# A change to a kernel

A Trainium2 kernel in raw Bass. Each change is traced through the code before it is run; then its result is given, and at the end why.

## The inputs

From the reference program:

~~~python
kernel_name = 'mk_seq_preln_d1_jaxref_r4_bfeaa9'
_drawn_inputs = setup_inputs
def setup_inputs(seed: int=0):
    np.random.seed(seed)
    _w = jnp.asarray
    def _L0_attn_setup():
        import jax, jax.numpy as jnp
        import numpy as np
        from jax import lax
        DIM = 256
        B, N = (4, 1024)
        def _rmsnorm(x, gamma):
            scale = jnp.asarray(x.shape[-1], x.dtype) ** 0.5
            norm = jnp.sqrt(jnp.sum(x * x, axis=-1, keepdims=True))
            return x / jnp.maximum(norm, 1e-12) * scale * gamma
        key = jax.random.key(seed)
        k1, k2 = jax.random.split(key)
        x = jax.random.normal(k1, (B, N, DIM), dtype=jnp.float32)
        w_qkva = jax.random.normal(k2, (3 * DIM, DIM), dtype=jnp.float32) * DIM ** (-0.5)
        gamma = jnp.ones((DIM,), dtype=jnp.float32)
        return {'x': x, 'w_qkva': w_qkva, 'gamma': gamma}
    _L0_attn_in = _L0_attn_setup()
    def _L0_ffn_setup():
        import jax, jax.numpy as jnp
        import numpy as np
        D_MODEL = 256
        HIDDEN = 1024
        NUM_ROUTED = 7
        TOP_K = 2
        def _swiglu(x_flat, wg, wu, wd):
            g = jnp.einsum('nd,edh->enh', x_flat, wg)
            u = jnp.einsum('nd,edh->enh', x_flat, wu)
            h = jax.nn.silu(g) * u
            return jnp.einsum('enh,ehd->end', h, wd)
        key = jax.random.key(seed)
        ks = jax.random.split(key, 8)
        s = 0.02
        return {'x': jax.random.normal(ks[0], (4, 512, D_MODEL), jnp.float32), 'router_w': jax.random.normal(ks[1], (NUM_ROUTED, D_MODEL), jnp.float32) * s, 'w_gate': jax.random.normal(ks[2], (NUM_ROUTED, D_MODEL, HIDDEN), jnp.float32) * s, 'w_up': jax.random.normal(ks[3], (NUM_ROUTED, D_MODEL, HIDDEN), jnp.float32) * s, 'w_down': jax.random.normal(ks[4], (NUM_ROUTED, HIDDEN, D_MODEL), jnp.float32) * s, 'sw_gate': jax.random.normal(ks[5], (1, D_MODEL, HIDDEN), jnp.float32) * s, 'sw_up': jax.random.normal(ks[6], (1, D_MODEL, HIDDEN), jnp.float32) * s, 'sw_down': jax.random.normal(ks[7], (1, HIDDEN, D_MODEL), jnp.float32) * s}
    _L0_ffn_in = _L0_ffn_setup()
    _d = {'L0_attn_x': _L0_attn_in['x'], 'L0_attn_w_qkva': _L0_attn_in['w_qkva'], 'L0_attn_gamma': _L0_attn_in['gamma'], 'L0_ffn_router_w': _L0_ffn_in['router_w'], 'L0_ffn_w_gate': _L0_ffn_in['w_gate'], 'L0_ffn_w_up': _L0_ffn_in['w_up'], 'L0_ffn_w_down': _L0_ffn_in['w_down'], 'L0_ffn_sw_gate': _L0_ffn_in['sw_gate'], 'L0_ffn_sw_up': _L0_ffn_in['sw_up'], 'L0_ffn_sw_down': _L0_ffn_in['sw_down']}
    _x0 = _d['L0_attn_x']
    _d['L0_attn_x'] = jax.random.normal(jax.random.fold_in(jax.random.key(seed), 1), (4, 1024, 256), dtype=_x0.dtype)
    del _x0
    return _d
def setup_inputs(seed=0):
    import zlib
    import numpy as np
    out = dict(_drawn_inputs(seed))
    spreads = {'L0_attn_gamma': (1.0, 0.2)}
    factors = {'L0_ffn_router_w': 4.691,
     'L0_ffn_w_gate': 3.991,
     'L0_ffn_w_up': 3.944,
     'L0_ffn_w_down': 3.948,
     'L0_ffn_sw_gate': 2.85,
     'L0_ffn_sw_up': 2.817,
     'L0_ffn_sw_down': 2.818}
    for name, (base, spread) in spreads.items():
        noise = np.random.default_rng([zlib.crc32(name.encode()), seed]).standard_normal(out[name].shape)
        drawn = base * np.exp(spread * noise) if base else spread * noise
        out[name] = jnp.asarray(drawn.astype(out[name].dtype))
    for name, factor in factors.items():
        out[name] = (out[name] * factor).astype(out[name].dtype)
    return out
~~~

## The kernel

This version passes the check below. Parts that the changes do not touch are left out, as marked.

~~~python
from contextlib import ExitStack
import concourse.bass as bass
from concourse import mybir
F32 = mybir.dt.float32
F32R = mybir.dt.float32r
I32 = mybir.dt.int32
ALU = mybir.AluOpType
ACT = mybir.ActivationFunctionType
AX_X = mybir.AxisListType.X
P = 128
SLOT = 256
EPS = 1e-5
TINY2 = 1e-24
LOWEST = -3.0e38
def preln_scan_moe_kernel(nc, x, w_qkva, gamma, router_w, w_gate, w_up, w_down,
                          sw_gate, sw_up, sw_down, out):
    B, S, D = x.shape
    E, _, H = w_gate.shape
    N = B * S
    TILES = N // P
    BT = S // P
    CH = 512
    CT = CH // P
    KD = D // P
    JH = H // P
    EP = 8
    TOP = 2
    ST = SLOT // P
    SHARED = N // SLOT
    SA = SHARED // 2
    SBN = SHARED - SA
    ROUTED = (TOP * N + E * (SLOT - 1)) // SLOT
    ROUTED += ROUTED % 2
    THR = N // SLOT
    ZEROS = 4
    PAIRS = JH // 2
    WPART = KD * H
# ... lines 38 to 40 left out
    z_dram = nc.dram_tensor("z_rows", [N, D], F32).ap()
    sorted_dram = nc.dram_tensor("sorted_rows", [ROUTED * SLOT, D], F32).ap()
    y_dram = nc.dram_tensor("expert_rows", [ROUTED * SLOT, D], F32).ap()
    BK = 32
    NBK = P // BK
    LD = 16 * NBK
    def piece_of(dram, slot, a):
        v = dram.rearrange("(s b j) (a c) -> s a j b c", b=SLOT // BK, j=BK, a=NBK)
        return v[bass.ds(slot, 1), a].rearrange("s j b c -> (s j) b c")
    def rows_of(dram, slot):
        return dram.rearrange("(s t p) d -> s p t d", p=P, t=ST)[bass.ds(slot, 1)].rearrange(
            "a p t d -> p (a t) d")
    with ExitStack() as ctx:
        base = [(nc.sbuf_base + 31) // 32 * 32]
        def place(name, shape, dtype=F32, at=None):
            free = 4
            for n in shape[1:]:
                free *= n
            if at is None:
                at = base[0]
                base[0] += (free + 31) // 32 * 32
            return nc.alloc_sbuf_tensor_at(name, shape, dtype, offset=at), at
        def sb(name, shape, dtype=F32, at=None):
            return place(name, shape, dtype, at)[0]
        resid = sb("resid", [P, TILES, D])
        raw = sb("raw", [P, 3, WPART])
        w_hi, w_lo, w_at = [], [], []
        for b in range(2):
# ... lines 69 to 71 left out
            w_lo.append(sb(f"w_lo{b}", [P, 3, WPART], F32R))
        h_hi, h_at = place("h_hi", [P, JH, SLOT], F32R)
        h_lo = sb("h_lo", [P, JH, SLOT], F32R)
        xs_hi, xs_at = place("xs_hi", [P, 2, KD, SLOT], F32R)
        xs_lo = sb("xs_lo", [P, 2, KD, SLOT], F32R)
        x_rows, rows_at = place("x_rows", [P, 2, SLOT // BK, KD * BK])
        y_rows = sb("y_rows", [P, 2, ST, D])
        silu = sb("silu", [P, 2, 2, SLOT])
        h32 = sb("h32", [P, 2, 2, SLOT])
        z_all = sb("z_all", [P, TILES, D], at=w_at[1])
        hT_at = w_at[1] + 4 * TILES * D
        hT_hi = sb("hT_hi", [P, 2, KD, CH], F32R, at=hT_at)
        hT_lo = sb("hT_lo", [P, 2, KD, CH], F32R, at=hT_at + 8 * KD * CH)
        a_sb = sb("a_sb", [P, 2, KD, CH], at=h_at)
        y_sb = sb("y_sb", [P, 2, KD, CH], at=h_at + 8 * KD * CH)
        w_nat = sb("w_nat", [P, 3 * KD, D], at=h_at)
        wT_32 = sb("wT_32", [P, KD, 3 * D], at=h_at + 8 * KD * CH)
        wT_hi = sb("wT_hi", [P, KD, 3 * D], F32R, at=rows_at + 8 * ST * D)
        wT_lo = sb("wT_lo", [P, KD, 3 * D], F32R, at=rows_at + 8 * ST * D + 12 * KD * D)
        zT = [sb("zT", [P, KD, CH], at=xs_at)] * (TILES // CT - 3) + [
            sb("zT_5", [P, KD, CH], at=hT_at + 8 * KD * CH), sb("zT_6", [P, KD, CH], at=hT_at),
            sb("zT_7", [P, KD, CH], at=hT_at + 4 * KD * CH)]
        incl = sb("incl", [P, EP, TILES], at=hT_at + 8 * KD * CH)
        cmp = sb("cmp", [P, EP, THR], at=hT_at + 8 * KD * CH + 1024)
        owner_c = sb("owner_c", [1, ROUTED, E], at=hT_at + 8 * KD * CH + 2048)
        GR = 8
        got = sb("got", [P, GR, TOP, D], at=w_at[0])
        ident = sb("ident", [P, P])
        below = sb("below", [P, P])
        ones = sb("ones", [P, P])
        zeros = sb("zeros", [P, D])
        eps = sb("eps", [P, CT])
        power = sb("power", [P, CT])
        r_nat = sb("r_nat", [E, D])
        rT = sb("rT", [P, KD, EP])
        g_nat = sb("g_nat", [KD, P])
        gT = sb("gT", [P, KD])
        stats1 = sb("stats1", [P, CT, 6])
        stats2 = sb("stats2", [P, CT, 6])
        mv1 = sb("mv1", [P, TILES, 2])
        mv2 = sb("mv2", [P, TILES, 2])
        scale1 = sb("scale1", [P, TILES])
        bias1 = sb("bias1", [P, TILES])
        scale2 = sb("scale2", [P, TILES])
        bias2 = sb("bias2", [P, TILES])
        p_var, p_rstd, p_len = (sb(n, [P, CT]) for n in ("p_var", "p_rstd", "p_len"))
        state = sb("state", [P, KD])
        iota_i = sb("iota_i", [P, 64], I32)
        iota_f = sb("iota_f", [P, 64])
        DESC, SLOTS, THRS = iota_f[:, 0:EP], iota_f[0:1, EP:EP + ROUTED], iota_f[:, 48:48 + THR]
        assert EP + ROUTED <= 48 and THR <= 16
        logits = sb("logits", [P, TILES, EP])
        first = sb("first", [P, TOP, TILES, EP])
        tmp = sb("tmp", [P, TILES, EP])
        count = sb("count", [P, EP, TILES])
# ... lines 127 to 139 left out
        ps = ctx.enter_context(nc.psum_tensor("ps", [P, 8, 512], F32))
        def sem(name):
            return ctx.enter_context(nc.semaphore(name))
        NC = N // CH
        x_in = [sem(f"x_in{g}") for g in range(NC)]
        small_in = sem("small_in")
        raw_in = [sem(f"raw_in{k}") for k in range(3)]
        consts = sem("consts")
        pool_step = sem("pool_step")
        dve_step = sem("dve_step")
        warm = sem("warm")
        prep = sem("prep")
        prep_done = sem("prep_done")
        wT_split = sem("wT_split")
        mv1_ready, mv2_ready = sem("mv1_ready"), sem("mv2_ready")
        scaled1 = sem("scaled1")
        h_ready1 = sem("h_ready1")
        hT_psum = sem("hT_psum")
        hT_rounded = sem("hT_rounded")
        hT_split = sem("hT_split")
        a_psum, kv_psum, q_psum = sem("a_psum"), sem("kv_psum"), sem("q_psum")
        a_ready = sem("a_ready")
        y_ready = sem("y_ready")
        o_ready = sem("o_ready")
# ... lines 164 to 188 left out
        gated = sem("gated")
        hhi_ready = sem("hhi_ready")
        h_ready = sem("h_ready")
        down_psum = sem("down_psum")
        down_free = sem("down_free")
        y_out = [sem("y_out0"), sem("y_out1")]
        got_in = [sem(f"got_in{k}") for k in range(GR)]
        mixed = sem("mixed")
        outs = sem("outs")
        POOL_LO = (0, 2)
        NB0 = SA + ROUTED
        def place_of(j, p):
            return j * ST + (p % ST + p // ST * (TILES // 2))
        block = ctx.enter_context(nc.Block())
        def raw_rows(gate, up, down):
            return (gate.rearrange("(p k) h -> p k h", p=P), up.rearrange("(p k) h -> p k h", p=P),
                    down.rearrange("(j p) d -> p j d", p=P))
        raw_v = [raw[:, 0, :].rearrange("p (k h) -> p k h", k=KD),
                 raw[:, 1, :].rearrange("p (k h) -> p k h", k=KD),
                 raw[:, 2, :].rearrange("p (j d) -> p j d", j=JH)]
        @block.sync
        def _(sp):
            for g in range(NC):
                sp.dma_start(resid[:, g * CT:(g + 1) * CT, :], x_t[:, g * CT:(g + 1) * CT, :]
                             ).then_inc(x_in[g], 16)
                if g == 0:
                    sp.wait_ge(small_in, 48)
            def load_x(n, slot, dram, par, at):
                sp.wait_ge(xT_psum, n + 1)
                for a in range(NBK):
                    sp.dma_start(x_rows[a * BK:(a + 1) * BK, par, :, :], piece_of(dram, slot, a)
                                 ).then_inc(x_ld[par], 16)
# ... lines 221 to 223 left out
            def store_z(g):
                sp.wait_ge(z_ready, g + 1)
                sp.dma_start(z_v[g], z_all[:, g * CT:(g + 1) * CT, :]).then_inc(z_out[g], 16)
            sp.wait_ge(zeros_made, 1)
            rows = sorted_dram.rearrange("(z k p) d -> z p k d", p=P, z=ZEROS)
# ... lines 229 to 237 left out
            def load_w(sources, m):
                for k, src in enumerate(sources):
                    sp.wait_ge(wlo_ready[k], m)
                    sp.dma_start(raw_v[k], src).then_inc(raw_in[k], 16)
            def load_expert(r, m):
                e = sp.value_load(owner[0:1, bass.ds(r, 1)], min_val=0, max_val=E - 1)
                def of(w):
                    return w[bass.ds(e, 1)].rearrange("a r c -> (a r) c")
                load_w(raw_rows(of(w_gate), of(w_up), of(w_down)), m)
# ... lines 247 to 267 left out
            def store(j):
                sp.wait_ge(mixed, j * (2 * TOP * ST) + 2 * TOP * ST)
                for half in range(2):
                    if half:
                        sp.wait_ge(down_free, j + (NB0 + 2))
                    t0 = j * ST + half * (TILES // 2)
                    sp.dma_start(out_t[:, bass.ds(t0, ST), :], resid[:, bass.ds(t0, ST), :]
                                 ).then_inc(outs, 16)
# ... lines 276 to 286 left out
        def _(pool):
            made = [0]
            def own(ins):
                made[0] += 1
                ins.then_inc(pool_step, 1)
            def step(ins):
                own(ins)
                pool.wait_ge(pool_step, made[0])
            own(pool.memset(ident[:, :], 0.0))
            own(pool.memset(below[:, :], 1.0))
            own(pool.memset(ones[:, :], 1.0))
            own(pool.memset(eps[:, :], EPS))
            own(pool.memset(power[:, :], -0.5))
            own(pool.iota(iota_i[:, 0:EP], pattern=[[-1, EP]], base=EP, channel_multiplier=0))
            own(pool.iota(iota_i[:, EP:48], pattern=[[1, 48 - EP]], base=0, channel_multiplier=0))
            own(pool.iota(iota_i[:, 48:64], pattern=[[SLOT, 16]], base=0, channel_multiplier=0))
            pool.wait_ge(pool_step, made[0])
            pool.affine_select(out=ident[:, :], in_=ident[:, :], compare_op=ALU.not_equal, fill=1.0,
                               base=0, pattern=[[-1, P]], channel_multiplier=1).then_inc(consts, 1)
            pool.affine_select(out=below[:, :], in_=below[:, :], compare_op=ALU.is_gt, fill=0.0,
                               base=0, pattern=[[1, P]], channel_multiplier=-1).then_inc(consts, 1)
            pool.tensor_copy(iota_f[:, :], iota_i[:, :]).then_inc(consts, 1)
            def inv_sqrt(out, a):
                step(pool.tensor_tensor(out, a, power[:, :], ALU.pow))
            def scales1(g):
                ts = slice(g * CT, (g + 1) * CT)
                pool.wait_ge(mv1_ready, g + 1)
                var, mean = mv1[:, ts, 1], mv1[:, ts, 0]
                step(pool.tensor_tensor(p_var[:, :], var, eps[:, :], ALU.add))
                inv_sqrt(p_rstd[:, :], p_var[:, :])
                step(pool.tensor_tensor(p_len[:, :], var, p_rstd[:, :], ALU.mult))
                step(pool.tensor_tensor(p_len[:, :], p_len[:, :], p_rstd[:, :], ALU.mult))
                step(pool.tensor_scalar(p_len[:, :], p_len[:, :], float(D), TINY2, ALU.mult, ALU.max))
                inv_sqrt(p_var[:, :], p_len[:, :])
                step(pool.tensor_tensor(p_var[:, :], p_var[:, :], p_rstd[:, :], ALU.mult))
                step(pool.tensor_scalar(scale1[:, ts], p_var[:, :], float(D) ** 0.5, None, ALU.mult))
                step(pool.tensor_tensor(p_len[:, :], mean, scale1[:, ts], ALU.mult))
                pool.tensor_scalar(bias1[:, ts], p_len[:, :], -1.0, None, ALU.mult
                                   ).then_inc(scaled1, 1)
                pool.wait_ge(scaled1, g + 1)
            def scales2(g):
                ts = slice(g * CT, (g + 1) * CT)
                pool.wait_ge(mv2_ready, g + 1)
                step(pool.tensor_tensor(p_var[:, :], mv2[:, ts, 1], eps[:, :], ALU.add))
                inv_sqrt(scale2[:, ts], p_var[:, :])
                step(pool.tensor_tensor(p_len[:, :], mv2[:, ts, 0], scale2[:, ts], ALU.mult))
                pool.tensor_scalar(bias2[:, ts], p_len[:, :], -1.0, None, ALU.mult
                                   ).then_inc(scaled2, 1)
                pool.wait_ge(scaled2, g + 1)
            def split_lo(k, m, buf):
                pool.wait_ge(whi_ready[k], m + 1)
                pool.tensor_tensor(w_lo[buf][:, k, :], raw[:, k, :], w_hi[buf][:, k, :].bitcast(F32),
                                   ALU.subtract).then_inc(wlo_ready[k], 1)
            pool.wait_ge(pool_step, made[0])
            for g in range(4):
# ... lines 342 to 353 left out
            for t in range(TILES):
                for k in range(TOP):
                    pool.indirect_dma_start(
                        sorted_dram, bass.IndirectOffsetOnAxis(ap=pos[:, k, t:t + 1], axis=0),
                        z_all[:, t, :], None, bounds_check=ROUTED * SLOT - 1).then_inc(scat, 16)
            for k in POOL_LO:
                split_lo(k, 1, 1)
# ... lines 361 to 366 left out
            for i in range(TILES // GR):
                for r in range(GR):
                    t = place_of(i * 2 + r // (2 * ST), r % (2 * ST))
                    if i:
                        j = (i - 1) * 2 + r // (2 * ST)
                        pool.wait_ge(mixed, 2 * TOP * ST * j + 2 * ST + r % (2 * ST) + 1)
                    for k in range(TOP):
                        pool.indirect_dma_start(
                            got[:, r, k, :], None, y_dram,
                            bass.IndirectOffsetOnAxis(ap=pos[:, k, t:t + 1], axis=0),
                            bounds_check=ROUTED * SLOT - 1).then_inc(got_in[r], 16)
        @block.scalar
        def _(act):
            for k, (dst, src) in enumerate((
                    (w_nat[:, :, :], w_qkva.rearrange("(e p) d -> p e d", p=P)),
                    (g_nat[:, :], gamma.rearrange("(k p) -> k p", p=P)),
                    (r_nat[:, :], router_w))):
                act.dma_start(dst, src).then_inc(small_in, 16)
            def h_rows(g):
                act.wait_ge(scaled1, g + 1)
                for t in range(g * CT, (g + 1) * CT):
                    last = act.activation(z_all[:, t, :], resid[:, t, :], ACT.Identity,
                                          scale=scale1[:, t:t + 1], bias=bias1[:, t:t + 1])
                last.then_inc(h_ready1, 1)
            act.wait_ge(consts, 3)
            act.activation(gT[:, :], ones[:, 0:KD], ACT.Sigmoid).then_inc(warm, 1)
            h_rows(0)
            act.wait_ge(prep, 1)
            act.wait_ge(warm, 1)
            act.activation(gT[:, :], ps[:, 6, 0:KD], ACT.Copy).then_inc(prep_done, 1)
            act.activation(rT[:, :, 0:E], ps[:, 7, 0:KD * E].rearrange("p (k e) -> p k e", k=KD),
                           ACT.Copy).then_inc(prep_done, 1)
            act.wait_ge(prep_done, 1)
            for k in range(KD):
                act.activation(wT_32[:, k, :].rearrange("p (a n) -> p a n", a=2),
                               ps[:, 2 * k:2 * k + 2, 0:3 * P], ACT.Copy,
                               scale=gT[:, k:k + 1]).then_inc(prep_done, 1)
            act.wait_ge(prep_done, 2 + KD)
            act.activation(wT_hi[:, :, :], wT_32[:, :, :], ACT.Copy).then_inc(prep_done, 1)
            def x_hi(n, par):
                act.wait_ge(xT_psum, n + 3)
                act.activation(xs_hi[:, par, :, :], ps[:, 6, :].rearrange("p (k n) -> p k n", k=KD),
                               ACT.Copy).then_inc(xhi_ready, 1)
            def z_rows(g):
                act.wait_ge(scaled2, g + 1)
                for t in range(g * CT, (g + 1) * CT):
                    last = act.activation(z_all[:, t, :], resid[:, t, :], ACT.Identity,
                                          scale=scale2[:, t:t + 1], bias=bias2[:, t:t + 1])
                last.then_inc(z_ready, 1)
            def h_hi_part(g):
                act.wait_ge(hT_psum, g + 1)
                if g >= 2:
                    act.wait_ge(q_psum, g - 1)
                act.activation(hT_hi[:, g % 2, :, :], ps[:, 0:2, :], ACT.Copy
                               ).then_inc(hT_rounded, 1)
            def zT_copy(g, bank):
                act.wait_ge(zT_psum, g + 1)
                if g >= 1:
                    act.wait_ge(lg_psum, g)
                act.activation(zT[g][:, :, :], ps[:, bank:bank + 2, :], ACT.Copy).then_inc(zT_ready, 1)
            h_hi_part(0)
            h_rows(1)
            for g in range(NC):
# ... lines 430 to 432 left out
                at = 2 + 2 * (g % 2)
                act.activation(a_sb[:, g % 2, :, :], ps[:, at:at + 2, :], ACT.Sigmoid
                               ).then_inc(a_ready, 1)
                if g + 2 < NC:
# ... lines 437 to 449 left out
            zT_copy(NC - 2, 4)
            def slot(n, u, r=None, m=None, load=None, last=False, between=()):
                for p in range(PAIRS):
                    q = n * PAIRS + p
# ... lines 454 to 466 left out
                if m is not None:
                    act.wait_ge(raw_in[2], load)
                    act.activation(w_hi[u][:, 2, :], raw[:, 2, :], ACT.Copy).then_inc(whi_ready[2], 1)
                if r is not None:
                    act.wait_ge(down_psum, n + 2)
# ... lines 472 to 478 left out
            act.wait_ge(gap_ready, 1)
            act.activation(mix_w[:, 0, :], gap[:, :], ACT.Sigmoid).then_inc(mix_ready, 1)
            act.activation(mix_w[:, 1, :], gap[:, :], ACT.Sigmoid, scale=-1.0).then_inc(mix_ready, 1)
            with act.Fori(1, SA // 2 - 1) as i:
                for u in range(2):
# ... lines 484 to 491 left out
            with act.Fori(0, SBN // 2 - 1) as i:
                for u in range(2):
                    slot(i * 2 + (NB0 + u), u)
            slot(NB0 + SBN - 2, 0)
            slot(NB0 + SBN - 1, 1, last=True)
        @block.tensor
        def _(pe):
            pe.wait_ge(consts, 3)
            pe.wait_ge(small_in, 48)
            pe.transpose(ps[:, 6, 0:KD], g_nat[:, :], ident[0:KD, 0:KD])
            for k in range(KD):
                pe.transpose(ps[:, 7, k * E:k * E + E], r_nat[:, k * P:(k + 1) * P], ident[0:E, 0:E])
            for k in range(KD):
                for e in range(3 * KD):
                    last = pe.transpose(ps[:, 2 * k + e // 3, (e % 3) * P:(e % 3 + 1) * P],
                                        w_nat[:, e, k * P:(k + 1) * P], ident[:, :])
            last.then_inc(prep, 1)
            pe.wait_ge(prep_done, 2 + KD)
            def turn(g, bank, signal):
                for kd in range(KD):
                    for k in range(CT):
                        last = pe.transpose(ps[:, bank + kd, k * P:(k + 1) * P],
                                            z_all[:, g * CT + k, kd * P:(kd + 1) * P], ident[:, :])
                last.then_inc(signal, 1)
            def turn_h(g):
                pe.wait_ge(h_ready1, g + 1)
                if g >= 1:
                    pe.wait_ge(hT_split, g)
                if g >= 4:
                    pe.wait_ge(lg_ready, g - 3)
                turn(g, 0, hT_psum)
            def turn_z(g, bank):
                pe.wait_ge(z_ready, g + 1)
                if g >= 1:
                    pe.wait_ge(lg_ready, g)
                turn(g, bank, zT_psum)
            def route(g, bank):
                pe.wait_ge(zT_ready, g + 1)
                if g >= 1:
                    pe.wait_ge(lg_ready, g)
                for k in range(CT):
                    for kd in range(KD):
                        last = pe.matmul(ps[:, bank, k * EP:k * EP + E],
                                         zT[g][:, kd, k * P:(k + 1) * P], rT[:, kd, 0:E],
                                         start=kd == 0, stop=kd == KD - 1)
                last.then_inc(lg_psum, 1)
            def project(g, part, bank, signal):
                c = g % 2
                for e in range(KD):
                    at = (part * KD + e) * P
                    terms = [(w, h, kd) for kd in range(KD)
                             for w, h in ((wT_hi, hT_hi), (wT_hi, hT_lo), (wT_lo, hT_hi))]
                    for i, (w, h, kd) in enumerate(terms):
                        last = pe.matmul(ps[:, bank + e, :], w[:, kd, at:at + P], h[:, c, kd, :],
                                         start=i == 0, stop=i == len(terms) - 1)
                last.then_inc(signal, 1)
            def turn_back(g, bank):
                pe.wait_ge(o_ready, g + 1)
                if g >= 1:
                    pe.wait_ge(res_ready, g)
                for k in range(CT):
                    for e in range(KD):
                        at = (k % 2) * D + e * P
                        last = pe.transpose(ps[:, bank + k // 2, at:at + P],
                                            y_sb[:, g % 2, e, k * P:(k + 1) * P], ident[:, :])
                last.then_inc(o_psum, 1)
            turn_h(0)
            pe.wait_ge(wT_split, 1)
            for g in range(NC):
                one = 2 + 2 * (g % 2)
                two = 6 - one
                pe.wait_ge(hT_split, g + 1)
                if g >= 1:
                    pe.wait_ge(y_ready, g)
                project(g, 2, one, a_psum)
                if g >= 1:
                    turn_back(g - 1, 6)
                if g >= 3:
                    route(g - 3, 0)
                if g >= 1:
                    pe.wait_ge(o_ready, g)
                project(g, 1, two, kv_psum)
                if g + 1 < NC:
                    turn_h(g + 1)
                pe.wait_ge(a_ready, g + 1)
                project(g, 0, one, q_psum)
                if g >= 2:
                    pe.wait_ge(hT_split, min(g + 2, NC))
                    turn_z(g - 2, 0)
            route(NC - 3, 0)
            turn_back(NC - 1, 2)
            turn_z(NC - 2, 4)
            pe.wait_ge(lg_ready, NC - 2)
            def last_route():
                pe.wait_ge(res_ready, NC)
                route(NC - 2, 7)
            def last_turn():
                pe.wait_ge(zT_ready, NC - 1)
                turn_z(NC - 1, 4)
            def ranks():
                pe.wait_ge(hot, 1)
                flat = tmp[:, :, :].rearrange("p t e -> p (t e)")
                pe.matmul(ps[:, 7, 0:TILES * EP], below[:, :], flat, start=True, stop=True)
                pe.matmul(ps[:, 7, TILES * EP:2 * TILES * EP], ones[:, :], flat, start=True, stop=True
                          ).then_inc(pre_psum, 1)
            def slot(n, u, buf, m=None, between=()):
                pe.wait_ge(x_split, n + 1)
                if m is not None:
# ... lines 600 to 602 left out
                for p in range(PAIRS):
                    q = n * PAIRS + p
                    pe.wait_ge(gated, q + 1)
                    for j in (2 * p, 2 * p + 1):
                        for part in range(2):
# ... lines 608 to 611 left out
                            for i, (w, xx, kd) in enumerate(terms):
                                last = pe.matmul(o, w[:, part, at[kd]:at[kd] + P], xx[:, u, kd, :],
                                                 start=i == 0, stop=i == len(terms) - 1)
                    last.then_inc(gu_psum, 1)
                    if p in between:
                        between[p]()
# ... lines 618 to 622 left out
                for p in range(PAIRS):
                    pe.wait_ge(h_ready, n * PAIRS + (p + 3))
                    for j in (2 * p, 2 * p + 1):
                        for t in range(ST):
                            terms = ((h_hi, hi), (h_hi, lo), (h_lo, hi))
                            for i, (hh, w) in enumerate(terms):
                                last = pe.matmul(ps[:, 4 + t, 0:D], hh[:, j, t * P:(t + 1) * P],
                                                 w[:, 2, j * D:(j + 1) * D],
                                                 start=j == 0 and i == 0,
                                                 stop=j == JH - 1 and i == len(terms) - 1)
                last.then_inc(down_psum, 1)
            for k in range(3):
                pe.wait_ge(wlo_ready[k], 1)
# ... lines 636 to 649 left out
        def _(dve):
# ... lines 651 to 653 left out
            def step(ins):
                made[0] += 1
                ins.then_inc(dve_step, 1)
                dve.wait_ge(dve_step, made[0])
# ... lines 658 to 660 left out
            step(dve.memset(keep[:, :, 0:1], 0.0))
            def statistics(g, stats, mv, signal):
                if g >= 1:
                    dve.wait_ge(signal, g)
                for k in range(CT):
                    last = dve.bn_stats(stats[:, k, :], resid[:, g * CT + k, :])
                step(last)
                for k in range(CT):
                    last = dve.bn_aggr(mv[:, g * CT + k, :], stats[:, k, :])
                last.then_inc(signal, 1)
            def statistics1(g):
                dve.wait_ge(x_in[g], 16)
                statistics(g, stats1, mv1, mv1_ready)
            def h_lo_part(g):
                dve.wait_ge(hT_rounded, g + 1)
                dve.tensor_tensor(hT_lo[:, g % 2, :, :], ps[:, 0:2, :],
                                  hT_hi[:, g % 2, :, :].bitcast(F32), ALU.subtract
                                  ).then_inc(hT_split, 1)
            def residual(g, bank=6):
                dve.wait_ge(o_psum, g + 1)
                rows = resid[:, g * CT:(g + 1) * CT, :]
                dve.tensor_tensor(rows, ps[:, bank:bank + 2, :].rearrange("p b (k d) -> p (b k) d", d=D), rows,
                                  ALU.add).then_inc(res_ready, 1)
                dve.wait_ge(res_ready, g + 1)
                statistics(g, stats2, mv2, mv2_ready)
            def take_logits(g, bank):
                dve.wait_ge(lg_psum, g + 1)
                dve.tensor_copy(logits[:, g * CT:(g + 1) * CT, 0:E],
                                ps[:, bank, 0:CT * EP].rearrange("p (k e) -> p k e", e=EP)[:, :, 0:E]
                                ).then_inc(lg_ready, 1)
            def scan(g):
# ... lines 692 to 696 left out
                for e in range(KD):
                    last = dve.tensor_tensor_scan(y_sb[:, c, e, :], a_sb[:, c, e, :], ps[:, kv + e, :],
                                                  state[:, e:e + 1] if c else 0.0, ALU.mult, ALU.add)
                last.then_inc(y_ready, 1)
                dve.wait_ge(y_ready, g + 1)
                if c == 0:
                    step(dve.tensor_copy(state[:, :], y_sb[:, c, :, CH - 1]))
            def times_q(g):
                c, q = g % 2, 2 + 2 * (g % 2)
                dve.wait_ge(q_psum, g + 1)
                dve.tensor_tensor(y_sb[:, c, :, :], ps[:, q:q + 2, :], y_sb[:, c, :, :], ALU.mult
                                  ).then_inc(o_ready, 1)
            def turn_x(n, par, nth):
                dve.wait_ge(x_ld[par], nth)
                for k in range(KD):
                    last = dve.transpose(ps[:, 6, k * SLOT:(k + 1) * SLOT].rearrange("p (b j) -> p b j", j=BK),
                                         x_rows[:, par, :, :].rearrange("p b (i k) -> p k b i", k=KD)[:, k])
                last.then_inc(xT_psum, 1)
            def x_lo(n, par):
                dve.wait_ge(xhi_ready, n + 1)
                dve.tensor_tensor(xs_lo[:, par, :, :], ps[:, 6, :].rearrange("p (k n) -> p k n", k=KD),
                                  xs_hi[:, par, :, :].bitcast(F32), ALU.subtract).then_inc(x_split, 1)
            statistics1(0)
            statistics1(1)
            dve.wait_ge(prep_done, 3 + KD)
            dve.tensor_tensor(wT_lo[:, :, :], wT_32[:, :, :], wT_hi[:, :, :].bitcast(F32), ALU.subtract
                              ).then_inc(wT_split, 1)
            h_lo_part(0)
            dve.wait_ge(wT_split, 1)
            for g in range(2, 4):
                statistics1(g)
            for g in range(NC):
                if g >= 1:
                    residual(g - 1)
                if g >= 3:
                    take_logits(g - 3, 0)
                scan(g)
                if g + 1 < NC:
                    h_lo_part(g + 1)
                else:
                    turn_x(0, 0, LD)
                    x_lo(0, 0)
# ... lines 739 to 743 left out
            def over_experts(a):
                return a.unsqueeze(2).broadcast_to([P, TILES, EP])
# ... lines 746 to 765 left out
            def rank():
# ... lines 767 to 800 left out
                dve.tensor_copy(owner[:, :], owner_f[:, :]).then_inc(routed, 1)
            def mix(j, u, nth):
                for k in range(TOP):
                    for p in range(2 * ST):
                        r = u * 2 * ST + p
                        if k == 0:
                            dve.wait_ge(got_in[r], nth)
                        else:
                            dve.wait_ge(mixed, j * (2 * TOP * ST) + (p + 1))
                        t = place_of(j, p)
                        row = resid[:, bass.ds(t, 1), :]
                        dve.scalar_tensor_tensor(out=row, in0=got[:, r, k:k + 1, :],
                                                 scalar=mix_w[:, k, bass.ds(t, 1)], in1=row,
                                                 op0=ALU.mult, op1=ALU.add).then_inc(mixed, 1)
            def split_hi(k, m, buf, load):
                dve.wait_ge(raw_in[k], load)
                dve.tensor_copy(w_hi[buf][:, k, :], raw[:, k, :]).then_inc(whi_ready[k], 1)
            def split_lo(k, m, buf, half):
                cols = slice(half * WPART // 2, (half + 1) * WPART // 2)
                dve.wait_ge(whi_ready[k], m + 1)
                ins = dve.tensor_tensor(w_lo[buf][:, k, cols], raw[:, k, cols],
                                        w_hi[buf][:, k, cols].bitcast(F32), ALU.subtract)
                if half:
                    ins.then_inc(wlo_ready[k], 1)
            def slot(n, u, nth, m=None, load=None, shared=None, back=None, between=()):
                for p in range(PAIRS):
                    q = n * PAIRS + p
# ... lines 828 to 830 left out
                    dve.tensor_tensor(h32[:, par, :, :], ps[:, 2 * par:2 * par + 2, SLOT:2 * SLOT],
                                      silu[:, par, :, :], ALU.mult).then_inc(gated, 1)
                    if m is not None and p < 2:
                        dve.wait_ge(gu_psum, n * PAIRS)
# ... lines 835 to 852 left out
                if shared is not None:
                    dve.wait_ge(down_psum, n + 2)
                    if back is not None:
                        dve.wait_ge(mixed, back * (4 * TOP * ST) + 2 * TOP * ST * (u + 1))
                    rows = resid[:, bass.ds(shared, ST), :]
                    dve.tensor_tensor(rows, ps[:, 4:6, 0:D], rows, ALU.add).then_inc(down_free, 1)
                    dve.wait_ge(down_free, n + 2)
            def choices():
                take_logits(NC - 1, 7)
                for k in range(TOP):
                    choose(k)
# ... lines 864 to 886 left out
_INS = ['L0_attn_x', 'L0_attn_w_qkva', 'L0_attn_gamma', 'L0_ffn_router_w', 'L0_ffn_w_gate',
        'L0_ffn_w_up', 'L0_ffn_w_down', 'L0_ffn_sw_gate', 'L0_ffn_sw_up', 'L0_ffn_sw_down']
def kernel(**inputs):
# ... lines 890 to 895 left out
    for name in _INS:
        a = _np.ascontiguousarray(inputs[name])
        arrays[f"in_{name}_dram"] = a
        args.append(nc.dram_tensor(f"in_{name}_dram", a.shape, _mybir.dt.from_np(a.dtype), kind="ExternalInput").ap())
    shape = inputs['L0_attn_x'].shape
    args.append(nc.dram_tensor("out_0_dram", shape, _mybir.dt.float32, kind="ExternalOutput").ap())
# ... lines 902 to 905 left out
~~~

## The check

Each version is built for the chip and then run in the instruction-level simulator with its race detector on. The run must end, and the outputs must be finite and agree with the reference within bounds. A version can fail by a data race, a semaphore race, a deadlock, NaN or inf, wrong values, a read of memory that it has not written, or a refusal by the build. The simulator fills memory that was never written with NaN and refuses most reads of bytes that still belong to an earlier tile.

## Change 1, to the kernel above

~~~diff
--- before.py
+++ after.py
@@ -85,9 +85,9 @@
         a_sb = sb("a_sb", [P, 2, KD, CH], at=h_at)
         y_sb = sb("y_sb", [P, 2, KD, CH], at=h_at + 8 * KD * CH)
         w_nat = sb("w_nat", [P, 3 * KD, D], at=h_at)
-        wT_32 = sb("wT_32", [P, KD, 3 * D], at=h_at + 8 * KD * CH)
-        wT_hi = sb("wT_hi", [P, KD, 3 * D], F32R, at=rows_at + 8 * ST * D)
-        wT_lo = sb("wT_lo", [P, KD, 3 * D], F32R, at=rows_at + 8 * ST * D + 12 * KD * D)
+        wT_32 = sb("wT_32", [P, 3, KD, D], at=h_at + 8 * KD * CH)
+        wT_hi = sb("wT_hi", [P, 3, KD, D], F32R, at=rows_at + 8 * ST * D)
+        wT_lo = sb("wT_lo", [P, 3, KD, D], F32R, at=rows_at + 8 * ST * D + 12 * KD * D)
         zT = [sb("zT", [P, KD, CH], at=xs_at)] * (TILES // CT - 3) + [
             sb("zT_5", [P, KD, CH], at=hT_at + 8 * KD * CH), sb("zT_6", [P, KD, CH], at=hT_at),
             sb("zT_7", [P, KD, CH], at=hT_at + 4 * KD * CH)]
@@ -106,15 +106,17 @@
         rT = sb("rT", [P, KD, EP])
         g_nat = sb("g_nat", [KD, P])
         gT = sb("gT", [P, KD])
+        warmed = sb("warmed", [P, 1])
         stats1 = sb("stats1", [P, CT, 6])
         stats2 = sb("stats2", [P, CT, 6])
         mv1 = sb("mv1", [P, TILES, 2])
         mv2 = sb("mv2", [P, TILES, 2])
+        var1 = sb("var1", [P, TILES])
         scale1 = sb("scale1", [P, TILES])
         bias1 = sb("bias1", [P, TILES])
         scale2 = sb("scale2", [P, TILES])
         bias2 = sb("bias2", [P, TILES])
-        p_var, p_rstd, p_len = (sb(n, [P, CT]) for n in ("p_var", "p_rstd", "p_len"))
+        p_var, p_len = (sb(n, [P, CT]) for n in ("p_var", "p_len"))
         state = sb("state", [P, KD])
         iota_i = sb("iota_i", [P, 64], I32)
         iota_f = sb("iota_f", [P, 64])
@@ -147,10 +149,12 @@
         consts = sem("consts")
         pool_step = sem("pool_step")
         dve_step = sem("dve_step")
-        warm = sem("warm")
         prep = sem("prep")
         prep_done = sem("prep_done")
+        wT_made = sem("wT_made")
+        wT_rounded = sem("wT_rounded")
         wT_split = sem("wT_split")
+        mv1_taken = sem("mv1_taken")
         mv1_ready, mv2_ready = sem("mv1_ready"), sem("mv2_ready")
         scaled1 = sem("scaled1")
         h_ready1 = sem("h_ready1")
@@ -195,6 +199,7 @@
         got_in = [sem(f"got_in{k}") for k in range(GR)]
         mixed = sem("mixed")
         outs = sem("outs")
+        PARTS = (2, 1, 0)
         POOL_LO = (0, 2)
         NB0 = SA + ROUTED
         def place_of(j, p):
@@ -311,16 +316,8 @@
             def scales1(g):
                 ts = slice(g * CT, (g + 1) * CT)
                 pool.wait_ge(mv1_ready, g + 1)
-                var, mean = mv1[:, ts, 1], mv1[:, ts, 0]
-                step(pool.tensor_tensor(p_var[:, :], var, eps[:, :], ALU.add))
-                inv_sqrt(p_rstd[:, :], p_var[:, :])
-                step(pool.tensor_tensor(p_len[:, :], var, p_rstd[:, :], ALU.mult))
-                step(pool.tensor_tensor(p_len[:, :], p_len[:, :], p_rstd[:, :], ALU.mult))
-                step(pool.tensor_scalar(p_len[:, :], p_len[:, :], float(D), TINY2, ALU.mult, ALU.max))
-                inv_sqrt(p_var[:, :], p_len[:, :])
-                step(pool.tensor_tensor(p_var[:, :], p_var[:, :], p_rstd[:, :], ALU.mult))
-                step(pool.tensor_scalar(scale1[:, ts], p_var[:, :], float(D) ** 0.5, None, ALU.mult))
-                step(pool.tensor_tensor(p_len[:, :], mean, scale1[:, ts], ALU.mult))
+                inv_sqrt(scale1[:, ts], var1[:, ts])
+                step(pool.tensor_tensor(p_len[:, :], mv1[:, ts, 0], scale1[:, ts], ALU.mult))
                 pool.tensor_scalar(bias1[:, ts], p_len[:, :], -1.0, None, ALU.mult
                                    ).then_inc(scaled1, 1)
                 pool.wait_ge(scaled1, g + 1)
@@ -389,20 +386,8 @@
                                           scale=scale1[:, t:t + 1], bias=bias1[:, t:t + 1])
                 last.then_inc(h_ready1, 1)
             act.wait_ge(consts, 3)
-            act.activation(gT[:, :], ones[:, 0:KD], ACT.Sigmoid).then_inc(warm, 1)
+            act.activation(warmed[:, :], ones[:, 0:1], ACT.Sigmoid)
             h_rows(0)
-            act.wait_ge(prep, 1)
-            act.wait_ge(warm, 1)
-            act.activation(gT[:, :], ps[:, 6, 0:KD], ACT.Copy).then_inc(prep_done, 1)
-            act.activation(rT[:, :, 0:E], ps[:, 7, 0:KD * E].rearrange("p (k e) -> p k e", k=KD),
-                           ACT.Copy).then_inc(prep_done, 1)
-            act.wait_ge(prep_done, 1)
-            for k in range(KD):
-                act.activation(wT_32[:, k, :].rearrange("p (a n) -> p a n", a=2),
-                               ps[:, 2 * k:2 * k + 2, 0:3 * P], ACT.Copy,
-                               scale=gT[:, k:k + 1]).then_inc(prep_done, 1)
-            act.wait_ge(prep_done, 2 + KD)
-            act.activation(wT_hi[:, :, :], wT_32[:, :, :], ACT.Copy).then_inc(prep_done, 1)
             def x_hi(n, par):
                 act.wait_ge(xT_psum, n + 3)
                 act.activation(xs_hi[:, par, :, :], ps[:, 6, :].rearrange("p (k n) -> p k n", k=KD),
@@ -417,7 +402,8 @@
                 act.wait_ge(hT_psum, g + 1)
                 if g >= 2:
                     act.wait_ge(q_psum, g - 1)
-                act.activation(hT_hi[:, g % 2, :, :], ps[:, 0:2, :], ACT.Copy
+                bank = 0 if g else 4
+                act.activation(hT_hi[:, g % 2, :, :], ps[:, bank:bank + 2, :], ACT.Copy
                                ).then_inc(hT_rounded, 1)
             def zT_copy(g, bank):
                 act.wait_ge(zT_psum, g + 1)
@@ -498,15 +484,17 @@
         def _(pe):
             pe.wait_ge(consts, 3)
             pe.wait_ge(small_in, 48)
-            pe.transpose(ps[:, 6, 0:KD], g_nat[:, :], ident[0:KD, 0:KD])
+            pe.transpose(ps[:, 7, 0:KD], g_nat[:, :], ident[0:KD, 0:KD])
             for k in range(KD):
-                pe.transpose(ps[:, 7, k * E:k * E + E], r_nat[:, k * P:(k + 1) * P], ident[0:E, 0:E])
-            for k in range(KD):
-                for e in range(3 * KD):
-                    last = pe.transpose(ps[:, 2 * k + e // 3, (e % 3) * P:(e % 3 + 1) * P],
-                                        w_nat[:, e, k * P:(k + 1) * P], ident[:, :])
+                last = pe.transpose(ps[:, 7, KD + k * E:KD + k * E + E], r_nat[:, k * P:(k + 1) * P],
+                                    ident[0:E, 0:E])
             last.then_inc(prep, 1)
-            pe.wait_ge(prep_done, 2 + KD)
+            for part in PARTS:
+                for k in range(KD):
+                    for e in range(KD):
+                        last = pe.transpose(ps[:, part, k * D + e * P:k * D + (e + 1) * P],
+                                            w_nat[:, part * KD + e, k * P:(k + 1) * P], ident[:, :])
+                last.then_inc(prep, 1)
             def turn(g, bank, signal):
                 for kd in range(KD):
                     for k in range(CT):
@@ -519,7 +507,7 @@
                     pe.wait_ge(hT_split, g)
                 if g >= 4:
                     pe.wait_ge(lg_ready, g - 3)
-                turn(g, 0, hT_psum)
+                turn(g, 0 if g else 4, hT_psum)
             def turn_z(g, bank):
                 pe.wait_ge(z_ready, g + 1)
                 if g >= 1:
@@ -538,11 +526,11 @@
             def project(g, part, bank, signal):
                 c = g % 2
                 for e in range(KD):
-                    at = (part * KD + e) * P
+                    at = e * P
                     terms = [(w, h, kd) for kd in range(KD)
                              for w, h in ((wT_hi, hT_hi), (wT_hi, hT_lo), (wT_lo, hT_hi))]
                     for i, (w, h, kd) in enumerate(terms):
-                        last = pe.matmul(ps[:, bank + e, :], w[:, kd, at:at + P], h[:, c, kd, :],
+                        last = pe.matmul(ps[:, bank + e, :], w[:, part, kd, at:at + P], h[:, c, kd, :],
                                          start=i == 0, stop=i == len(terms) - 1)
                 last.then_inc(signal, 1)
             def turn_back(g, bank):
@@ -556,13 +544,14 @@
                                             y_sb[:, g % 2, e, k * P:(k + 1) * P], ident[:, :])
                 last.then_inc(o_psum, 1)
             turn_h(0)
-            pe.wait_ge(wT_split, 1)
             for g in range(NC):
                 one = 2 + 2 * (g % 2)
                 two = 6 - one
                 pe.wait_ge(hT_split, g + 1)
                 if g >= 1:
                     pe.wait_ge(y_ready, g)
+                if g == 0:
+                    pe.wait_ge(wT_split, 1)
                 project(g, 2, one, a_psum)
                 if g >= 1:
                     turn_back(g - 1, 6)
@@ -570,10 +559,14 @@
                     route(g - 3, 0)
                 if g >= 1:
                     pe.wait_ge(o_ready, g)
+                if g == 0:
+                    pe.wait_ge(wT_split, 2)
                 project(g, 1, two, kv_psum)
                 if g + 1 < NC:
                     turn_h(g + 1)
                 pe.wait_ge(a_ready, g + 1)
+                if g == 0:
+                    pe.wait_ge(wT_split, 3)
                 project(g, 0, one, q_psum)
                 if g >= 2:
                     pe.wait_ge(hT_split, min(g + 2, NC))
@@ -668,12 +661,18 @@
                 for k in range(CT):
                     last = dve.bn_aggr(mv[:, g * CT + k, :], stats[:, k, :])
                 last.then_inc(signal, 1)
+                dve.wait_ge(signal, g + 1)
             def statistics1(g):
                 dve.wait_ge(x_in[g], 16)
-                statistics(g, stats1, mv1, mv1_ready)
+                statistics(g, stats1, mv1, mv1_taken)
+                ts = slice(g * CT, (g + 1) * CT)
+                step(dve.tensor_scalar(var1[:, ts], mv1[:, ts, 1], EPS, TINY2 / D, ALU.add, ALU.mult))
+                dve.tensor_tensor(var1[:, ts], var1[:, ts], mv1[:, ts, 1], ALU.max
+                                  ).then_inc(mv1_ready, 1)
             def h_lo_part(g):
                 dve.wait_ge(hT_rounded, g + 1)
-                dve.tensor_tensor(hT_lo[:, g % 2, :, :], ps[:, 0:2, :],
+                bank = 0 if g else 4
+                dve.tensor_tensor(hT_lo[:, g % 2, :, :], ps[:, bank:bank + 2, :],
                                   hT_hi[:, g % 2, :, :].bitcast(F32), ALU.subtract
                                   ).then_inc(hT_split, 1)
             def residual(g, bank=6):
@@ -716,13 +715,27 @@
                 dve.wait_ge(xhi_ready, n + 1)
                 dve.tensor_tensor(xs_lo[:, par, :, :], ps[:, 6, :].rearrange("p (k n) -> p k n", k=KD),
                                   xs_hi[:, par, :, :].bitcast(F32), ALU.subtract).then_inc(x_split, 1)
+            def prepare(nth, part):
+                dve.wait_ge(prep, nth + 2)
+                dve.tensor_tensor(wT_32[:, part, :, :], ps[:, part, :].rearrange("p (k n) -> p k n", k=KD),
+                                  gT[:, :].unsqueeze(2).broadcast_to([P, KD, D]), ALU.mult
+                                  ).then_inc(wT_made, 1)
+                dve.wait_ge(wT_made, nth + 1)
+                dve.tensor_copy(wT_hi[:, part, :, :], wT_32[:, part, :, :]).then_inc(wT_rounded, 1)
+                dve.wait_ge(wT_rounded, nth + 1)
+                dve.tensor_tensor(wT_lo[:, part, :, :], wT_32[:, part, :, :],
+                                  wT_hi[:, part, :, :].bitcast(F32), ALU.subtract).then_inc(wT_split, 1)
             statistics1(0)
+            dve.wait_ge(prep, 1)
+            dve.tensor_copy(gT[:, :], ps[:, 7, 0:KD])
+            dve.tensor_copy(rT[:, :, 0:E], ps[:, 7, KD:KD + KD * E].rearrange("p (k e) -> p k e", k=KD)
+                            ).then_inc(prep_done, 1)
+            dve.wait_ge(prep_done, 1)
+            prepare(0, PARTS[0])
+            prepare(1, PARTS[1])
             statistics1(1)
-            dve.wait_ge(prep_done, 3 + KD)
-            dve.tensor_tensor(wT_lo[:, :, :], wT_32[:, :, :], wT_hi[:, :, :].bitcast(F32), ALU.subtract
-                              ).then_inc(wT_split, 1)
             h_lo_part(0)
-            dve.wait_ge(wT_split, 1)
+            prepare(2, PARTS[2])
             for g in range(2, 4):
                 statistics1(g)
             for g in range(NC):
~~~

### Trace

1. The diff, in order.
 - `wT_32`, `wT_hi`, `wT_lo` become `[P, 3, KD, D]`, at the same addresses.
 - New `warmed` [P,1] and `var1` [P,TILES]; `p_rstd` goes.
 - Semaphores: `warm` goes; `wT_made`, `wT_rounded`, `mv1_taken` arrive. `PARTS = (2, 1, 0)`.
 - Pool: `scales1` shrinks to three operations on `var1` and `mv1`.
 - ACT: the weight preparation goes; `h_hi_part(0)` reads banks 4 and 5.
 - PE: gamma and router transposes go to bank 7, weight part `part` to bank `part`; `prep` is incremented four times; `turn_h(0)` writes banks 4 and 5; `project` indexes by part; waits on `wT_split` 1, 2, 3 appear inside trip g = 0.
 - DVE: `statistics` ends in a wait, `statistics1` makes `var1`, `h_lo_part(0)` reads banks 4 and 5, `prepare` does scale, rounding and subtraction, and the start-up order changes.

2. Shapes and overlays. Each weight buffer held KD*3*D = 1536 floats per partition and still holds 3*2*256 = 1536, or 6144 bytes. `wT_32` at `h_at + 8192` stays within `y_sb` (8192 bytes), and `w_nat` ends at `h_at + 6144`, below it. Index check: the transpose of `w_nat[:, part*KD+e, k*P:(k+1)*P]` lands at bank `part`, columns k*256 + e*128. `prepare` views that as (k n) and `project` reads `w[:, part, kd, e*P:...]`. For part 2, k 1, e 1, the columns are 384..511 on both sides, inside one 512-float bank. The layout agrees.

3. Is the shorter scale formula right? The old chain gave sqrt(D) * rstd / sqrt(max(D*var*rstd^2, TINY2)), with rstd = (var+EPS)^-0.5. That equals 1/sqrt(max(var, (var+EPS)*TINY2/D)). The new code forms `(var + EPS) * (TINY2 / D)`, then the max with var, then power -0.5. Identical algebra; 1e-24/256 is about 4e-27, still a normal fp32 number.

4. Ordering around `var1`. `statistics` waits for its `mv1_taken` count before `mv1` is read; the `tensor_scalar` is under `step`; the max then carries `mv1_ready`, which Pool awaits as g + 1 before reading both `var1` and `mv1`. Pool's reads of `scale1` and `p_len` are separated by `step`, and `bias1` by `scaled1`. Every byte has a writer before its reader.

5. Is `gT` complete before `prepare` reads it? Its `tensor_copy` has no increment; the following `rT` copy increments `prep_done`, awaited as 1. The Trainium skill's VectorE page warns that a same-engine read after write needs a semaphore or an intervening operation. Here both the `rT` copy and a wait on that copy's completion stand between, and the DVE queue is in order. Inside `prepare`, `wT_made` nth+1 and `wT_rounded` nth+1 separate the dependent operations. Closed.

6. `prep` counts: 1 after the small transposes, then 2, 3, 4 for parts 2, 1, 0. `prepare(nth)` waits nth + 2, so 2, 3, 4. `project(0, 2)`, `(0, 1)`, `(0, 0)` wait `wT_split` 1, 2, 3. Each projection has its weights. The PE wait on `prep_done` is gone, but `rT` is first read in `route(0, 0)`, long after `wT_split` has reached 3.

7. Could the start-up lock? `h_lo_part(0)` needs ACT's `hT_rounded`, which needs `turn_h(0)`, which needs `h_rows(0)`, `scales1(0)` and `statistics1(0)`. That last stands first on DVE. `prepare(2)` needs only `prep` 4, issued before `turn_h(0)`. No cycle shows. Operands are legal: each new DVE instruction has at most one PSUM input, and the F32R output of a `tensor_copy` also appears in `split_hi`. `warmed` is written once and never read.

8. Banks in trip g = 0, where `one` = 2 and `two` = 4. `project(0, 2, 2)` writes banks 2 and 3. Part 2's weights sat in bank 2 and `prepare(0, 2)` read them; `wT_split` 1 closes that. `project(0, 1, 4)` writes banks 4 and 5, where the first h tile sat; `hT_split` 1 comes after both ACT's rounding and DVE's subtraction of that tile. Closed too.

9. Next on PE, in the same trip:
 `if g + 1 < NC: turn_h(g + 1)`
 This is `turn_h(1)`, which writes banks 0 and 1 through `turn(g, 0 if g else 4, hT_psum)`. Bank 1 held part 1, read by `prepare(1, 1)`, and the wait `wT_split` 2 stands earlier. Bank 0 held part 0. Its reader is `prepare(2, PARTS[2])`, with part 0:
 `dve.tensor_tensor(wT_32[:, part, :, :], ps[:, part, :]..., ALU.mult)`
 What keeps `turn_h(1)` behind that read?

10. Its own waits are `h_ready1 >= 2` and, as g = 1, `hT_split >= 1`; the `lg_ready` wait needs g >= 4. DVE's order is `prepare(1)`, `statistics1(1)`, `h_lo_part(0)`, `prepare(2)`. `hT_split` reaches 1 at the end of `h_lo_part(0)`, before the bank 0 read is issued.
 `h_ready1` 2 comes from ACT's `h_rows(1)`, which waits `scaled1` 2, hence `mv1_ready` 2, hence `statistics1(1)`; again before `prepare(2)`. ACT's preceding `h_hi_part(0)` depends only on PE and on `h_rows(0)`.
 PE's earlier waits reach `wT_split` 2 only. The wait on 3 comes after `turn_h(1)` and after `a_ready`:
 `pe.wait_ge(wT_split, 3)` then `project(g, 0, one, q_psum)`.

11. Could an unprinted line supply the order? `prepare(2)` signals through `wT_made`, `wT_rounded` and `wT_split` at 3, all shown in the diff and awaited only by DVE itself or by that late PE wait. A later DVE signal such as `mv1_ready` 3 feeds `scaled1` 3, beyond the 2 that `h_rows(1)` needs. No path exists.

12. So PE may write bank 0, all 128 partitions, while or before DVE reads it for part 0. The Trainium skill on PSUM says a TensorE write and a VectorE read on the same bank and quadrant at once collide, and the hardware does not arbitrate. In time DVE may usually win, since PE runs `project(0, 1)` first, but no semaphore demands it.

13. A remaining place: `wT_32` shares bytes with `y_sb`. `scan(0)` writes `y_sb` on DVE after `prepare(2)`, with the step waits of `statistics1(2)` and `statistics1(3)` between. Sound. Bank 7 is next written by `turn_back(0, 6)`, after `o_ready` 1, well past the reads.

14. Weighing: layout, arithmetic, counts and start-up progress hold. The one fault is the unordered pair on bank 0, `turn_h(1)` against `prepare(2, 0)`. It is missing from the ordering on every schedule, so the race detector is expected to report it; wrong values would need an unlucky timing. The forecast is a data race.

Verdict before the run: it fails with a data race (chance of passing: 5 in 100).

### Result

The version failed with a data race.

~~~text
PsumBankConflict: PSUM bank conflict (core 0): PE WRITE(ps) and the earlier DVE READ(ps) both use PSUM bank 0, partitions 0-31, and nothing orders them: the earlier instruction is DVE instruction #34 and engine PE is only synchronized with DVE instructions through #33.
Prior Instruction I-4127 : DVE TensorTensor wait:S[prep]>=4 out=[dt.float32@wT_32_69_set:[[1536, 128], [1, 512]]] in=[dt.float32@ps_set:[[4096, 128], [1, 512]], dt.float32@gT_89_set:[[2, 128], [1, 2], [0, 256]]] op=AluOpType.mult  update:S[wT_made]++1
Current Instruction I-1767 :  PE Matmult wait:S[hT_split]>=1 out=[dt.float32@ps_set:[[4096, 128], [1, 128]]] in=[dt.float32@ident_80_set:[[128, 128], [1, 128]], dt.float32@z_all_63_set+1024:[[8192, 128], [1, 128]]] start_tensor_calc=True stop_tensor_calc=True is_transpose=True tile_size=(128, 128) tile_position=(0, 0) 
~~~

## Trying a fix

Step 10 found it: the current Matmult, waiting `hT_split` >= 1, is `turn_h(1)`; DVE instruction #34, waiting `prep` >= 4, is `prepare(2, PARTS[2])` on bank 0. PE is synchronized only through #33. The `wT_split` 3 wait must precede `turn_h(1)`; no other printed bank reuse lacks its wait.

~~~diff
--- before.py
+++ after.py
@@ -563,9 +563,9 @@
                     pe.wait_ge(wT_split, 2)
                 project(g, 1, two, kv_psum)
+                if g == 0:
+                    pe.wait_ge(wT_split, 3)
                 if g + 1 < NC:
                     turn_h(g + 1)
                 pe.wait_ge(a_ready, g + 1)
-                if g == 0:
-                    pe.wait_ge(wT_split, 3)
                 project(g, 0, one, q_psum)
                 if g >= 2:
~~~

The third `wT_split` increment follows the bank 0 read on DVE, so waiting for it orders that read before `turn_h(1)`, and still covers `project(0, 0)`. It cannot lock: `prepare(2)` needs `prep` 4 and the end of `h_lo_part(0)`, whose PE work is `turn_h(0)`, all issued earlier. No count changes. The remaining risk is a later fault hidden by the early stop, perhaps in a left-out line that used the old start-up order; the printed overlays and banks look sound. Chance of passing: 88 in 100.

The patched version passed the check.

The pass confirms the missing order and shows no second fault behind it in the simulator; the patched version was not run on a chip. The patch cures the fault but orders more than needed: `wT_made` at 3 already follows the bank 0 read. `turn_h(1)` gives up its possible overlap with the rounding and subtraction of part 0, which `wT_split` 3 also covers. The rest of the change stays.

## Why change 1 failed

The rule is the check's, and the Trainium skill's PSUM page asks for the same guard by bank and quadrant: two engines on one bank and quadrant need an order. In the original kernel `pe.wait_ge(prep_done, 2 + KD)` held `turn_h(0)` behind all the weight reads. By that page an overlap on a chip raises a collision error, and the colliding read mostly gets wrong data. A write that landed wholly before the read would give wrong weights with no collision. Whether the 24 matmuls PE issues first always let DVE finish was not run on a chip.

The trace in hindsight. The forecast was right. Steps 9 to 11 decided it, and they hold. Step 12's remark that DVE may usually win in time remains not run. The patched version's pass bears out, for this check and its inputs, the scale formula where `var` is the larger term of the max, the weight layout, the start-up progress and step 13's ordering of `wT_32` against `scan(0)`, since the repair only moves one wait. The trace named no second fault, and none showed.

To carry over. When a single preparation phase is split so that part of it runs after the consumer starts, check for each PSUM bank and quadrant that some chain of waits puts the next access by another engine after the last earlier access there, and not merely after an earlier instruction in that engine's queue.
